# A change to a kernel

A Trainium2 kernel in raw Bass. Each change is traced through the code before it is run; then its result is given, and at the end why.

## The inputs

From the reference program:

~~~python
kernel_name = 'mk_adj_preln_d1_adj_r2_bb32ed'
_drawn_inputs = setup_inputs
def setup_inputs(seed: int=0):
    np.random.seed(seed)
    _w = jnp.asarray
    def _rec_inputs():
        import jax
        import jax.numpy as jnp
        _gk = jax.random.key(seed)
        x = -8.776e-05 + 1 * jax.random.normal(jax.random.fold_in(_gk, 1), (10000, 128), jnp.float32)
        _a = jax.random.bernoulli(jax.random.fold_in(_gk, 2), 0.0016, (10000, 10000))
        _a = jnp.logical_or(_a, jnp.eye(10000, dtype=bool))
        _af = _a.astype(jnp.float32)
        _af = _af * jax.random.uniform(jax.random.fold_in(_gk, 3), (10000, 10000), jnp.float32, 0.05, 1)
        adj = _af
        return (x, adj)
    x, adj = _rec_inputs()
    def _L0_gnn_setup():
        import jax, jax.numpy as jnp
        import numpy as np
        N_USER = 10000
        N_ITEM = 10000
        HID = 128
        key = jax.random.key(seed)
        k1, k2, k3, k4, k5, k6, k7 = jax.random.split(key, 7)
        scale = 1.0 / np.sqrt(HID)
        return {'user_feat': jax.random.normal(k1, (N_USER, HID), dtype=jnp.float32), 'item_feat': jax.random.normal(k2, (N_ITEM, HID), dtype=jnp.float32), 'adj': jax.random.uniform(k3, (N_USER, N_ITEM), dtype=jnp.float32), 'W_item': jax.random.uniform(k4, (HID, HID), dtype=jnp.float32, minval=-scale, maxval=scale), 'b_item': jax.random.uniform(k5, (HID,), dtype=jnp.float32, minval=-scale, maxval=scale), 'W_user': jax.random.uniform(k6, (HID, HID), dtype=jnp.float32, minval=-scale, maxval=scale), 'b_user': jax.random.uniform(k7, (HID,), dtype=jnp.float32, minval=-scale, maxval=scale)}
    _L0_gnn_all = _L0_gnn_setup()
    _L0_gnn_in = {k: v for k, v in _L0_gnn_all.items() if k in ('item_feat', 'W_item', 'b_item', 'W_user', 'b_user')}
    del _L0_gnn_all
    return {'x': x, 'adj': adj, 'L0_gnn_item_feat': _L0_gnn_in['item_feat'], 'L0_gnn_W_item': _L0_gnn_in['W_item'], 'L0_gnn_b_item': _L0_gnn_in['b_item'], 'L0_gnn_W_user': _L0_gnn_in['W_user'], 'L0_gnn_b_user': _L0_gnn_in['b_user']}
def setup_inputs(seed=0):
    import zlib
    import numpy as np
    out = dict(_drawn_inputs(seed))
    spreads = {}
    factors = {}
    for name, (base, spread) in spreads.items():
        noise = np.random.default_rng([zlib.crc32(name.encode()), seed]).standard_normal(out[name].shape)
        drawn = base * np.exp(spread * noise) if base else spread * noise
        out[name] = jnp.asarray(drawn.astype(out[name].dtype))
    for name, factor in factors.items():
        out[name] = (out[name] * factor).astype(out[name].dtype)
    return out
~~~

## The kernel

This version passes the check below. Parts that the changes do not touch are left out, as marked.

~~~python
from contextlib import ExitStack
import concourse.bass as bass
from concourse import mybir
P = 128
N_USER = 10000
N_ITEM = 10000
HID = 128
EPS = 1e-5
ACC_BANKS = 4
BANK_PITCH = 512
SLOT_W = ACC_BANKS * BANK_PITCH
BANK_W = 512
GROUP_W = ACC_BANKS * BANK_W
GROUPS = -(-N_USER // GROUP_W)
LAST_BANK_W = N_USER - (GROUPS * ACC_BANKS - 1) * BANK_W
BLOCK = 32
SLICES = HID // BLOCK
UNIT_BLOCKS = BANK_W // BLOCK
GROUP_BLOCKS = GROUP_W // BLOCK
WARM_BLOCKS = P // BLOCK
RING_GAP = 96
CHUNKS = N_ITEM // P
REM = N_ITEM - CHUNKS * P
A_SLOTS = 8
S_SLOTS = 4
PAIR = 2
ROWS_BLOCK = 64
REM_ROWS = 3 * REM + 2
REM_HI = 2 * REM
DMA_SCRATCH = 8192
REM_AFTER = 30
TRIO = 3
TRIOS = CHUNKS // TRIO
TRIO_W = TRIO * P
H_BANKS = 2
LEAD = 2
ITEM_SLOTS = 2
PIECE_TRIOS = 2
PIECES = TRIOS // PIECE_TRIOS
PIECE_W = PIECE_TRIOS * TRIO_W
PIECE_TILES = PIECE_TRIOS * TRIO
UNITS = ACC_BANKS
BODY = 12
H_REM_AT = 28
BU_AT = 24
WU_AT = 4
FREE = 1
QUARTERED = 2
HALVED = 10
ROWS_AT = 14
SMALL_AFTER = 18
PARTS = ACC_BANKS - 1
GATHERS = 2 * SLICES - 1
WARM_FIRST = 7
WARM_THEN = 4
assert 0 < LAST_BANK_W <= BANK_W <= BANK_PITCH and BANK_W % BLOCK == 0 and SLICES * BLOCK == P
assert CHUNKS % TRIO == 0 and PIECES * PIECE_TRIOS == TRIOS
assert REM_ROWS <= ROWS_BLOCK and PAIR * ROWS_BLOCK <= P and ACC_BANKS % PAIR == 0
F32 = mybir.dt.float32
F32R = mybir.dt.float32r
ALU = mybir.AluOpType
ACT = mybir.ActivationFunctionType
AX_X = mybir.AxisListType.X
SUM_EVERY = 2
NORM_EVERY = 5
REM_EVERY = 4
FIRST = {"sum": 22, "mean": 33, "centre": 34, "square": 37, "sum_squares": 38, "wide_every": 4, "eps": 55, "sqrt": 57,
         "root": 58, "norm": 59, "user": 61, "rem_round": 50, "rem_subtract": 52, "rem": 66}
LATER = {"sum": 6, "mean": 18, "centre": 19, "square": 22, "sum_squares": 23, "wide_every": 5, "eps": 44, "sqrt": 46,
         "root": 47, "norm": 50, "turned": 53, "turned_lo": 54, "user": 57, "rem_round": 38, "rem_subtract": 40, "rem": 66}
X_AT = 14
AHEAD = 2
def unit_at(c, at, every):
    k, rest = divmod(c - at, every)
    return k if rest == 0 and 0 <= k < UNITS else None
def at_of(g, step):
    return (FIRST if g == 0 else LATER)[step]
def bank_w(g, k):
    return LAST_BANK_W if g == GROUPS - 1 and k == ACC_BANKS - 1 else BANK_W
def blocks(g, k):
    return slice(k * UNIT_BLOCKS, k * UNIT_BLOCKS + -(-bank_w(g, k) // BLOCK))
def parts_of(g, c):
    if g > 0 or c >= QUARTERED + HALVED:
        return 1
    return ACC_BANKS if c < QUARTERED else ACC_BANKS // 2
def parts_before(c):
    return sum(parts_of(0, i) - 1 for i in range(c))
def group_w(g):
    return sum(bank_w(g, k) for k in range(ACC_BANKS))
def graph_layer(nc, adj_tiles, adj_rem, item_t, x_slices, x_t, w_item_and_bias, w_user_t, b_user, out_t):
    with ExitStack() as ctx:
        def sb(name, shape, dt=F32):
            return ctx.enter_context(nc.sbuf_tensor(name, shape, dt))
        def sem(name):
            return ctx.enter_context(nc.semaphore(name))
# ... lines 96 to 98 left out
        wu = sb("wu", [P, HID])
        wu_lo = nc.alloc_sbuf_tensor_at("wu_lo", [P, HID], F32R, offset=wu_at)
        wu_hi = sb("wu_hi", [P, HID], F32R)
        sb("gap", [P, RING_GAP])
        hi_ring = sb("hi_ring", [P, S_SLOTS, SLOT_W], F32R)
        h_hi = sb("h_hi", [P, CHUNKS, HID], F32R)
        h_lo = sb("h_lo", [P, CHUNKS, HID], F32R)
        ring_at = nc.sbuf_base
        a_ring = sb("a_ring", [P, A_SLOTS, SLOT_W])
        lo_ring = nc.alloc_sbuf_tensor_at("lo_ring", [P, A_SLOTS, SLOT_W], F32R, offset=ring_at)
        a_rem = sb("a_rem", [P, PAIR, BANK_W])
        rem_parts = sb("rem_parts", [P, PAIR, BANK_W], F32R)
        h_rem = sb("h_rem", [P, HID], F32R)
        bu = sb("bu", [1, HID])
        bu_hi = sb("bu_hi", [1, HID], F32R)
        bu_lo = sb("bu_lo", [1, HID], F32R)
        items_at = nc.sbuf_base
        items = sb("items", [P, ITEM_SLOTS, PIECE_W])
        turned_hi = nc.alloc_sbuf_tensor_at("turned_hi", [P, 2, BANK_W], F32R, offset=items_at)
        turned_lo = nc.alloc_sbuf_tensor_at("turned_lo", [P, BANK_W], F32R, offset=items_at + 2 * BANK_W * 4)
        items_rem = sb("items_rem", [P, REM])
        h_full = sb("h_full", [P, H_BANKS, TRIO, HID])
        h_full_rem_at = nc.sbuf_base
# ... lines 122 to 127 left out
        normed_t = sb("normed_t", [P, UNIT_BLOCKS, BLOCK])
        squares = normed_t
        stat = sb("stat", [P, 5, GROUP_BLOCKS])
        sums, var, std, inv, root = (stat[:, i, :] for i in range(5))
        banks = [[ctx.enter_context(nc.psum_tensor(f"acc{half}{k}", [P, 512], F32)) for k in range(ACC_BANKS)] for half in range(2)]
        h_banks, h_rem_bank, warm_bank = banks[1][2:4], banks[1][1], banks[1][0]
        def acc_of(g):
            return banks[g % 2]
        def columns_of(blocks_tile):
            return blocks_tile[:, :, :].rearrange("p b i -> p (b i)")
        w_item_loaded = sem("w_item_loaded")
        user_loaded = sem("user_loaded")
# ... lines 140 to 143 left out
        part_hi = sem("part_hi")
        part_lo = sem("part_lo")
# ... lines 146 to 148 left out
        rem_lo_set = sem("rem_lo_set")
# ... lines 150 to 154 left out
        turned_hi_set = sem("turned_hi_set")
        turned_lo_set = sem("turned_lo_set")
# ... lines 157 to 170 left out
        rem_set = sem("rem_set")
        hi_written = sem("hi_written")
        lo_written = sem("lo_written")
        chunk_used = [sem(f"chunk_used{s}") for s in range(S_SLOTS)]
        acc_done = sem("acc_done")
        y_ready = [sem(f"y_ready{k}") for k in range(ACC_BANKS)]
        stored = sem("stored")
        last_stored = sem("last_stored")
        rem_used = sem("rem_used")
# ... lines 180 to 190 left out
        normed_t_ready = sem("normed_t_ready")
        user_done = sem("user_done")
# ... lines 193 to 195 left out
        def _(sp):
            def load_piece(piece):
                slot = piece % ITEM_SLOTS
                if piece >= ITEM_SLOTS:
                    sp.wait_ge(h_done, PIECE_TRIOS * (piece - ITEM_SLOTS + 1))
                sp.dma_start(items[:, slot, :], item_t[:, piece * PIECE_W:(piece + 1) * PIECE_W]).then_inc(item_loaded[slot], 16)
            def load_tile(g, c):
                n = g * CHUNKS + c
                s, old = n % A_SLOTS, n - A_SLOTS
                if old >= 0:
                    sp.wait_ge(chunk_used[old % S_SLOTS], old // S_SLOTS + 1)
                sp.dma_start(a_ring[:, s, 0:group_w(g)], adj_tiles[n, :, 0:group_w(g)]).then_inc(a_loaded[s], 16)
            def load_rem(g):
                if g > 0:
                    sp.wait_ge(rem_lo_set, PAIR * g)
                for k in range(ACC_BANKS):
                    row, n = k % PAIR * ROWS_BLOCK, BANK_W
                    sp.dma_start(a_rem[row:row + REM_ROWS, k // PAIR, 0:n], adj_rem[g * ACC_BANKS + k, :, 0:n]).then_inc(rem_loaded, 16)
            def load_small():
                sp.dma_start(items_rem[:, :], item_t[:, CHUNKS * P:N_ITEM]).then_inc(item_rem_loaded, 16)
                sp.dma_start(wu[:, :], w_user_t).then_inc(user_loaded, 16)
                sp.dma_start(bu[:, :], b_user).then_inc(user_loaded, 16)
            def store(k):
                sp.wait_ge(y_ready[k], GROUPS)
                sp.dma_start(out_t[GROUPS - 1, :, k, 0:bank_w(GROUPS - 1, k)], y[:, k, 0:bank_w(GROUPS - 1, k)]).then_inc(last_stored, 16)
            sp.dma_start(items[:, 0, 0:TRIO_W], item_t[:, 0:TRIO_W]).then_inc(item_first_loaded, 16)
            load_tile(0, 0)
            sp.dma_start(items[:, 0, TRIO_W:PIECE_W], item_t[:, TRIO_W:PIECE_W]).then_inc(item_loaded[0], 16)
            load_tile(0, 1)
            load_tile(0, 2)
            load_piece(1)
            for c in range(3, A_SLOTS):
                if c == PIECE_TILES:
                    load_piece(2)
                load_tile(0, c)
            for g in range(GROUPS):
                for c in range(CHUNKS):
                    if g == 0 and c == SMALL_AFTER:
                        load_small()
                    if c == REM_AFTER:
                        load_rem(g)
                    if g == 0 and c % PIECE_TILES == 0 and 2 <= c // PIECE_TILES < PIECES - 1:
                        load_piece(c // PIECE_TILES + 1)
                    if g > 0 or c >= A_SLOTS:
                        load_tile(g, c)
            for k in range(ACC_BANKS):
                store(k)
            sp.wait_ge(last_stored, 16 * ACC_BANKS)
        @block.gpsimd
        def _(pool):
            nc.gpsimd.memset(normed_t[:, 0:WARM_BLOCKS, :], 1.0).then_inc(warm_set, 1)
            def load_rows(g, k):
                pool.dma_start(rows[:, blocks(g, k), :], x_slices[g, :, blocks(g, k), :]).then_inc(rows_loaded[k], 16)
            def load_x(g, k):
                pool.dma_start(y[:, k, 0:bank_w(g, k)], x_t[g, :, k, 0:bank_w(g, k)]).then_inc(x_loaded, 16)
            def gather(arrived):
                pool.dma_start(gathered[:, 0, :], sums[:, :]).then_inc(arrived, 16)
                for turn in range(1, SLICES):
                    at = turn * BLOCK
                    pool.dma_start(gathered[0:P - at, turn, :], sums[at:P, :]).then_inc(arrived, 16)
                    pool.dma_start(gathered[P - at:P, turn, :], sums[0:at, :]).then_inc(arrived, 16)
            def gather_sums(g):
                pool.wait_ge(summed, UNITS * (g + 1))
                gather(sums_gathered)
            def gather_squares(g):
                pool.wait_ge(mean_ready, g + 1)
                pool.wait_ge(squares_summed, UNITS * (g + 1))
                gather(squares_gathered)
# ... lines 264 to 272 left out
            for g in range(GROUPS):
# ... lines 274 to 292 left out
                if g + 1 < GROUPS:
                    for k in range(UNITS):
                        pool.wait_ge(normed_t_ready, g * UNITS + k + 1)
                        load_rows(g + 1, k)
        @block.scalar
        def _(act):
            act.dma_start(wi_bi[:, :, :], w_item_and_bias).then_inc(w_item_loaded, 16)
            def tile_there(g, c):
                n = g * CHUNKS + c
                act.wait_ge(a_loaded[n % A_SLOTS], (n // A_SLOTS + 1) * 16)
            def slot_free(g, c):
                n = g * CHUNKS + c
                if n >= S_SLOTS:
                    act.wait_ge(chunk_used[n % S_SLOTS], n // S_SLOTS)
            def round_hi(g, c):
                n, cols = g * CHUNKS + c, slice(0, group_w(g))
                tile_there(g, c)
                slot_free(g, c)
                nc.scalar.copy(hi_ring[:, n % S_SLOTS, cols], a_ring[:, n % A_SLOTS, cols]).then_inc(hi_written, 1)
            def round_part(c, part, parts):
                s, r, w = c % A_SLOTS, c % S_SLOTS, GROUP_W // parts
                if part == 0:
                    tile_there(0, c)
                    slot_free(0, c)
                cols = slice(part * w, (part + 1) * w)
                nc.scalar.copy(hi_ring[:, r, cols], a_ring[:, s, cols]).then_inc(part_hi if part < parts - 1 else hi_written, 1)
            def h_first_round_hi():
                act.wait_ge(h_first_summed, 1)
                nc.scalar.copy(h_hi[:, 0, :], h_full[:, 0, 0, :]).then_inc(h_first_hi_set, 1)
            def h_round_hi(trio):
                if trio == 0:
                    act.wait_ge(h_summed, 1)
                    nc.scalar.copy(h_hi[:, 1:TRIO, :], h_full[:, 0, 1:TRIO, :]).then_inc(h_hi_set, 1)
                    return
                act.wait_ge(h_summed, trio + 1)
                nc.scalar.copy(h_hi[:, trio * TRIO:(trio + 1) * TRIO, :], h_full[:, trio % H_BANKS, :, :]).then_inc(h_hi_set, 1)
            def h_rem_round():
                act.wait_ge(h_rem_summed, 1)
                for part in range(PAIR):
                    for at in (0, REM_HI):
                        row = part * ROWS_BLOCK + at
                        nc.scalar.copy(h_rem[row:row + REM, :], h_full_rem[:, :]).then_inc(rem_set, 1)
            def bu_round():
                act.wait_ge(user_loaded, 2 * 16)
                nc.scalar.copy(bu_hi[:, :], bu[:, :]).then_inc(bu_hi_set, 1)
            def wu_round():
                nc.scalar.copy(wu_hi[:, :], wu[:, :]).then_inc(wu_hi_set, 1)
            def left_over_round(g, part):
                if part == 0:
                    act.wait_ge(rem_loaded, (g + 1) * (16 * ACC_BANKS))
                    if g > 0:
                        act.wait_ge(rem_used, g)
                rows_p = slice(part * ROWS_BLOCK, part * ROWS_BLOCK + REM_ROWS)
                nc.scalar.copy(rem_parts[rows_p, :, :], a_rem[rows_p, :, :]).then_inc(rem_hi_set, 1)
            def turned_round(g, k):
                u, v, n = g * UNITS + k, (g - 1) * UNITS + k, bank_w(g, k)
                act.wait_ge(normed_t_ready, u + 1)
                if v >= 2:
                    act.wait_ge(user_done, u - 1)
                nc.scalar.copy(turned_hi[:, v % 2, 0:n], columns_of(normed_t)[:, 0:n]).then_inc(turned_hi_set, 1)
            def square(g, k):
                u, b = g * UNITS + k, blocks(g, k)
                n = b.stop - b.start
                act.wait_ge(centred_ready, u + 1)
                if k > 0:
                    act.wait_ge(squares_summed, u)
                elif g == 1:
                    act.wait_ge(user_done, u)
                elif g > 1:
                    act.wait_ge(turned_lo_set, u - UNITS)
                nc.scalar.activation(squares[:, 0:n, :], rows[:, b, :], ACT.Square).then_inc(squares_ready, 1)
            def root_of_var(g):
                act.wait_ge(var_ready, g + 1)
                nc.scalar.activation(std, var, ACT.Sqrt).then_inc(std_ready, 1)
            for g in range(GROUPS):
                for c in range(CHUNKS):
# ... lines 369 to 383 left out
                        bu_round()
                    if g == 0 and c == H_REM_AT + 4:
                        h_rem_round()
                    if g == 1 and c == WU_AT:
                        wu_round()
                    if c - at_of(g, "rem_round") in (0, REM_EVERY):
                        left_over_round(g, (c - at_of(g, "rem_round")) // REM_EVERY)
                    k = unit_at(c, at_of(g, "square"), at_of(g, "wide_every"))
                    if k is not None:
                        square(g, k)
                    if c == at_of(g, "sqrt"):
                        root_of_var(g)
                    k = unit_at(c, at_of(g, "turned"), NORM_EVERY) if g > 0 else None
                    if k is not None:
                        turned_round(g, k)
        @block.vector
        def _(dve):
            def subtract_lo(g, c):
                n, cols = g * CHUNKS + c, slice(0, group_w(g))
                s, r = n % A_SLOTS, n % S_SLOTS
                dve.wait_ge(hi_written, n + 1)
                nc.vector.tensor_tensor(lo_ring[:, s, cols], a_ring[:, s, cols], hi_ring[:, r, cols], ALU.subtract).then_inc(lo_written, 1)
            def subtract_part(c, part, parts):
                s, r, w = c % A_SLOTS, c % S_SLOTS, GROUP_W // parts
                if part < parts - 1:
# ... lines 409 to 412 left out
                nc.vector.tensor_tensor(lo_ring[:, s, cols], a_ring[:, s, cols], hi_ring[:, r, cols],
                                        ALU.subtract).then_inc(part_lo if part < parts - 1 else lo_written, 1)
            def h_first_add_bias():
                dve.wait_ge(h_first_done, 1)
                nc.vector.tensor_tensor(h_full[:, 0, 0, :], h_rem_bank[:, 0:HID], bi, ALU.add).then_inc(h_first_summed, 1)
            def h_first_subtract_lo():
                dve.wait_ge(h_first_hi_set, 1)
                nc.vector.tensor_tensor(h_lo[:, 0, :], h_full[:, 0, 0, :], h_hi[:, 0, :], ALU.subtract).then_inc(h_first_lo_set, 1)
# ... lines 421 to 431 left out
            def h_subtract_lo(trio):
# ... lines 433 to 437 left out
                nc.vector.tensor_tensor(h_lo[:, trio * TRIO:(trio + 1) * TRIO, :], h_full[:, trio % H_BANKS, :, :],
                                        h_hi[:, trio * TRIO:(trio + 1) * TRIO, :], ALU.subtract).then_inc(h_lo_set, 1)
            def h_rem_add_bias():
                dve.wait_ge(h_rem_done, 1)
                nc.vector.tensor_tensor(h_full_rem[:, :], h_rem_bank[0:REM, 0:HID], bi[0:REM, :], ALU.add).then_inc(h_rem_summed, 1)
            def h_rem_subtract_lo():
                dve.wait_ge(rem_set, 2 * PAIR)
                nc.vector.tensor_tensor(h_rem_lo[:, :], h_full_rem[:, :], h_rem[0:REM, :], ALU.subtract).then_inc(h_rem_lo_set, 1)
            def bu_subtract_lo():
                dve.wait_ge(bu_hi_set, 1)
                nc.vector.tensor_tensor(bu_lo[:, :], bu[:, :], bu_hi[:, :], ALU.subtract).then_inc(bu_lo_set, 1)
            def wu_subtract_lo():
                dve.wait_ge(wu_hi_set, 1)
                dve.wait_ge(user_done, UNITS)
                nc.vector.tensor_tensor(wu_lo[:, :], wu[:, :], wu_hi[:, :], ALU.subtract).then_inc(wu_lo_set, 1)
            def left_over_subtract(g, part):
                rows_p = slice(part * ROWS_BLOCK + REM_HI, part * ROWS_BLOCK + REM_HI + REM)
                dve.wait_ge(rem_hi_set, g * PAIR + part + 1)
                nc.vector.tensor_tensor(rem_parts[rows_p, :, :], a_rem[rows_p, :, :], rem_parts[rows_p, :, :],
                                        ALU.subtract).then_inc(rem_lo_set, 1)
            def turned_subtract(g, k):
                u, v, n = g * UNITS + k, (g - 1) * UNITS + k, bank_w(g, k)
                dve.wait_ge(turned_hi_set, v + 1)
                if v > 0:
                    dve.wait_ge(user_done, u)
                nc.vector.tensor_tensor(turned_lo[:, 0:n], columns_of(normed_t)[:, 0:n], turned_hi[:, v % 2, 0:n],
                                        ALU.subtract).then_inc(turned_lo_set, 1)
            def sum_rows(g, k):
                b = blocks(g, k)
                dve.wait_ge(rows_loaded[k], 16 * (g + 1))
                nc.vector.reduce_sum(sums[:, b], rows[:, b, :], AX_X).then_inc(summed, 1)
            def mean_step(g):
                n = blocks(g, UNITS - 1).stop
                dve.wait_ge(sums_gathered, GATHERS * 16 * (g + 1))
                nc.vector.reduce_sum(inv[:, 0:n], gathered[:, :, 0:n].rearrange("p s b -> p b s"), AX_X).then_inc(mean_ready, 1)
            def wide(b):
                return [P, b.stop - b.start, BLOCK]
            def centre(g, k):
                b = blocks(g, k)
                dve.wait_ge(mean_ready, g + 1)
                nc.vector.scalar_tensor_tensor(out=rows[:, b, :], in0=inv[:, b].unsqueeze(2).broadcast_to(wide(b)), scalar=-1.0 / HID,
                                               in1=rows[:, b, :], op0=ALU.mult, op1=ALU.add).then_inc(centred_ready, 1)
            def sum_squares(g, k):
                u, b = g * UNITS + k, blocks(g, k)
                n = b.stop - b.start
                dve.wait_ge(squares_ready, u + 1)
                nc.vector.reduce_sum(sums[:, b], squares[:, 0:n, :], AX_X).then_inc(squares_summed, 1)
            def add_eps(g):
                n = blocks(g, UNITS - 1).stop
                dve.wait_ge(squares_gathered, GATHERS * 16 * (g + 1))
                nc.vector.reduce_sum(root[:, 0:n], gathered[:, :, 0:n].rearrange("p s b -> p b s"), AX_X).then_inc(var_summed, 1)
                dve.wait_ge(var_summed, g + 1)
                nc.vector.tensor_scalar(var[:, 0:n], root[:, 0:n], 1.0 / HID, EPS, ALU.mult, ALU.add).then_inc(var_ready, 1)
            steps = 4
            def root_step(g):
                dve.wait_ge(std_ready, g + 1)
                nc.vector.reciprocal(inv, std).then_inc(chain, 1)
                dve.wait_ge(chain, g * steps + 1)
                nc.vector.tensor_tensor(root, inv, var, ALU.mult).then_inc(chain, 1)
                dve.wait_ge(chain, g * steps + 2)
                nc.vector.tensor_tensor(inv, root, std, ALU.add).then_inc(chain, 1)
                dve.wait_ge(chain, g * steps + 3)
                nc.vector.tensor_scalar(root, inv, 0.5, None, ALU.mult).then_inc(chain, 1)
                dve.wait_ge(chain, g * steps + 4)
                nc.vector.reciprocal(inv, root).then_inc(root_ready, 1)
            def norm(g, k):
                u, b = g * UNITS + k, blocks(g, k)
                n = b.stop - b.start
                dve.wait_ge(root_ready, g + 1)
                nc.vector.scalar_tensor_tensor(out=rows[:, b, :], in0=rows[:, b, :], scalar=0.0,
                                               in1=inv[:, b].unsqueeze(2).broadcast_to(wide(b)), op0=ALU.max,
                                               op1=ALU.mult).then_inc(normed_ready, 1)
                dve.wait_ge(normed_ready, u + 1)
                if g == 0 and k > 0:
                    dve.wait_ge(user_done, u)
                nc.vector.transpose(normed_t[:, 0:n, :], rows[:, b, :]).then_inc(normed_t_ready, 1)
            def empty(g, k):
                cols = y[:, k, 0:bank_w(g, k)]
                dve.wait_ge(x_loaded, 16 * ACC_BANKS * (g + 1))
                if k < PARTS:
                    dve.wait_ge(acc_done, g * PARTS + k + 1)
                else:
                    n = (g + 1) * CHUNKS - 1
                    dve.wait_ge(chunk_used[n % S_SLOTS], n // S_SLOTS + 1)
                nc.vector.scalar_tensor_tensor(out=cols, in0=acc_of(g)[k][:, 0:bank_w(g, k)], scalar=0.0, in1=cols,
                                               op0=ALU.max, op1=ALU.add).then_inc(y_ready[k], 1)
            dve.wait_ge(w_item_loaded, 16)
            h_first_add_bias()
            h_add_bias(0)
            for g in range(GROUPS):
                for c in range(CHUNKS):
# ... lines 529 to 562 left out
                    elif c == AHEAD:
                        empty(g - 1, 2)
                        empty(g - 1, 3)
                    if g == 1 and c == WU_AT + 1:
                        wu_subtract_lo()
                    if c - at_of(g, "rem_subtract") in (0, REM_EVERY):
                        left_over_subtract(g, (c - at_of(g, "rem_subtract")) // REM_EVERY)
# ... lines 570 to 581 left out
                    k = unit_at(c, at_of(g, "sum_squares"), at_of(g, "wide_every"))
                    if k is not None:
                        sum_squares(g, k)
                    k = unit_at(c, at_of(g, "norm"), NORM_EVERY)
                    if k is not None:
                        norm(g, k)
                    k = unit_at(c, at_of(g, "turned_lo"), NORM_EVERY) if g > 0 else None
                    if k is not None:
                        turned_subtract(g, k)
            for k in range(ACC_BANKS):
                empty(GROUPS - 1, k)
        @block.tensor
        def _(pe):
            def warm(times):
                for _ in range(times):
                    warm_in = normed_t[:, 0:WARM_BLOCKS, :].rearrange("p b i -> p (b i)")
                    nc.tensor.matmul(warm_bank[:, 0:P], warm_in, warm_in, start=True, stop=True, skip_group_check=True)
            def h_trio(trio):
                piece, part = divmod(trio, PIECE_TRIOS)
                slot, bank = piece % ITEM_SLOTS, h_banks[trio % H_BANKS]
                if trio == 0:
                    pe.wait_ge(item_first_loaded, 16)
                else:
                    pe.wait_ge(item_loaded[slot], 16 * (piece // ITEM_SLOTS + 1))
                if trio >= H_BANKS:
                    pe.wait_ge(h_summed, trio - H_BANKS + 1)
                for m in range(TRIO):
                    at = part * TRIO_W + m * P
                    out = h_rem_bank[:, 0:HID] if trio == 0 and m == 0 else bank[:, m * HID:(m + 1) * HID]
                    last = nc.tensor.matmul(out, items[:, slot, at:at + P], wi,
                                            start=(m == 0 or (trio, m) == (0, 1)), stop=True, skip_group_check=True)
                    if trio == 0 and m == 0:
                        last.then_inc(h_first_done, 1)
                last.then_inc(h_done, 1)
            def h_rem_product():
                pe.wait_ge(item_rem_loaded, 16)
                nc.tensor.matmul(h_rem_bank[0:REM, 0:HID], items_rem[:, :], wi,
                                 start=True, stop=True, skip_group_check=True).then_inc(h_rem_done, 1)
            def user_product(g, k):
                if (g, k) == (0, 0):
                    pe.wait_ge(user_loaded, 2 * 16)
                pe.wait_ge(normed_t_ready, g * UNITS + k + 1)
                columns = columns_of(normed_t)[:, 0:bank_w(g, k)]
                nc.tensor.matmul(acc_of(g)[k][:, 0:bank_w(g, k)], wu[:, :], columns, start=False, stop=False,
                                 skip_group_check=True).then_inc(user_done, 1)
            def user_parts(g, k):
                u, v, n, out = g * UNITS + k, (g - 1) * UNITS + k, bank_w(g, k), acc_of(g)[k]
                if v == 0:
                    pe.wait_ge(wu_lo_set, 1)
                pe.wait_ge(turned_hi_set, v + 1)
                nc.tensor.matmul(out[:, 0:n], wu_lo[:, :], turned_hi[:, v % 2, 0:n], start=False, stop=False, skip_group_check=True)
                nc.tensor.matmul(out[:, 0:n], wu_hi[:, :], turned_hi[:, v % 2, 0:n], start=False, stop=False, skip_group_check=True)
                pe.wait_ge(turned_lo_set, v + 1)
                nc.tensor.matmul(out[:, 0:n], wu_hi[:, :], turned_lo[:, 0:n], start=False, stop=False,
                                 skip_group_check=True).then_inc(user_done, 1)
            def left_over(g):
                if g == 0:
                    pe.wait_ge(rem_set, 2 * PAIR)
                    pe.wait_ge(rem_moved, 16 * 3 * PAIR)
                pe.wait_ge(rem_lo_set, PAIR * (g + 1))
                for k in range(ACC_BANKS):
                    row, n = k % PAIR * ROWS_BLOCK, bank_w(g, k)
                    rows_k = slice(row, row + REM_ROWS)
                    last = nc.tensor.matmul(acc_of(g)[k][:, 0:n], h_rem[rows_k, :], rem_parts[rows_k, k // PAIR, 0:n],
                                            start=False, stop=False, skip_group_check=True)
                last.then_inc(rem_used, 1)
            def tile(g, c, over=range(ACC_BANKS)):
                n, acc = g * CHUNKS + c, acc_of(g)
                s, r = n % A_SLOTS, n % S_SLOTS
                parts = parts_of(g, c)
                for k in over:
                    part, within = divmod(k, ACC_BANKS // parts)
                    if within == 0 and part < parts - 1:
                        pe.wait_ge(part_hi, parts_before(c) + part + 1)
                    elif within == 0:
                        pe.wait_ge(hi_written, n + 1)
                    if c == 0 and g > 1:
                        pe.wait_ge(y_ready[k], g - 1)
                    cols = slice(k * BANK_W, k * BANK_W + bank_w(g, k))
                    hi, lo = hi_ring[:, r, cols], lo_ring[:, s, cols]
                    nc.tensor.matmul(acc[k][:, 0:bank_w(g, k)], h_lo[:, c, :], hi, start=(c == 0), stop=False, skip_group_check=True)
                    nc.tensor.matmul(acc[k][:, 0:bank_w(g, k)], h_hi[:, c, :], hi, start=False, stop=False, skip_group_check=True)
                    if within == 0 and part < parts - 1:
                        pe.wait_ge(part_lo, parts_before(c) + part + 1)
                    elif within == 0:
                        pe.wait_ge(lo_written, n + 1)
                    last = nc.tensor.matmul(acc[k][:, 0:bank_w(g, k)], h_hi[:, c, :], lo, start=False, stop=(c == CHUNKS - 1),
                                            skip_group_check=True)
                    if k == PARTS:
                        last.then_inc(chunk_used[r], 1)
                    elif c == CHUNKS - 1:
                        last.then_inc(acc_done, 1)
            pe.wait_ge(warm_set, 1)
            warm(WARM_FIRST)
            pe.wait_ge(w_item_loaded, 16)
            h_trio(0)
            warm(WARM_THEN)
            for g in range(GROUPS):
                if g == 1:
                    pe.wait_ge(h_summed, TRIOS)
                    pe.wait_ge(h_rem_summed, 1)
                for c in range(CHUNKS):
                    if g == 0:
# ... lines 685 to 690 left out
                                h_trio(c // TRIO + LEAD + part)
                        if c == H_REM_AT:
                            h_rem_product()
                    k = unit_at(c, at_of(g, "user"), NORM_EVERY)
                    if k is not None and g == 0:
                        user_product(g, k)
                    elif k is not None:
                        user_parts(g, k)
                    if c == at_of(g, "rem"):
                        left_over(g)
                    if g == 0 and c == 0:
                        pe.wait_ge(h_first_lo_set, 1)
                    elif g == 0 and (c == 1 or c % TRIO == 0):
                        pe.wait_ge(h_lo_set, c // TRIO + 1)
                    if g < GROUPS - 1 or c < CHUNKS - 2:
                        tile(g, c)
            for c in (CHUNKS - 2, CHUNKS - 1):
                tile(GROUPS - 1, c, range(PARTS))
            for c in (CHUNKS - 2, CHUNKS - 1):
                tile(GROUPS - 1, c, range(PARTS, ACC_BANKS))
def kernel(x, adj, L0_gnn_item_feat, L0_gnn_W_item, L0_gnn_b_item, L0_gnn_W_user, L0_gnn_b_user):
    import numpy as np
    import concourse.bacc as bacc
    from concourse.bass_utils import run_bass_kernel_spmd
    x, adj = np.asarray(x), np.asarray(adj)
    full = CHUNKS * P
    tiles = np.zeros((GROUPS * GROUP_W, CHUNKS, P), np.float32)
    tiles[:N_USER] = adj[:, :full].reshape(N_USER, CHUNKS, P)
    left = np.zeros((GROUPS * GROUP_W, REM), np.float32)
    left[:N_USER] = adj[:, full:]
    left_rows = np.ones((GROUPS * ACC_BANKS, REM_ROWS, BANK_W), np.float32)
    for part in range(3):
        left_rows[:, part * REM:(part + 1) * REM] = left.reshape(GROUPS * ACC_BANKS, BANK_W, REM).transpose(0, 2, 1)
    x_padded = np.zeros((GROUPS * GROUP_W, HID), np.float32)
    x_padded[:N_USER] = x
    arrays = {
        "adj_tiles": tiles.reshape(GROUPS, GROUP_W, CHUNKS, P).transpose(0, 2, 3, 1).reshape(GROUPS * CHUNKS, P, GROUP_W),
        "adj_rem": left_rows,
        "item_t": np.asarray(L0_gnn_item_feat).T,
        "x_slices": x_padded.reshape(GROUPS, GROUP_BLOCKS, BLOCK, SLICES, BLOCK).transpose(0, 3, 2, 1, 4).reshape(GROUPS, P, GROUP_BLOCKS, BLOCK),
        "x_t": x_padded.reshape(GROUPS, ACC_BANKS, BANK_W, HID).transpose(0, 3, 1, 2),
        "w_item_and_bias": np.stack([np.asarray(L0_gnn_W_item).T, np.tile(np.asarray(L0_gnn_b_item).reshape(1, HID), (P, 1))], axis=1),
        "w_user_t": np.asarray(L0_gnn_W_user).T,
        "b_user": np.asarray(L0_gnn_b_user).reshape(1, HID),
    }
    nc = bacc.Bacc("TRN2", target_bir_lowering=False, num_devices=1, dynamic_dma_scratch_size=DMA_SCRATCH)
    given, args = {}, []
    for name, a in arrays.items():
        a = np.ascontiguousarray(a)
        given[f"in_{name}"] = a
        args.append(nc.dram_tensor(f"in_{name}", a.shape, mybir.dt.from_np(a.dtype), kind="ExternalInput").ap())
    out_t = nc.dram_tensor("out_t", (GROUPS, HID, ACC_BANKS, BANK_W), F32, kind="ExternalOutput").ap()
    graph_layer(nc, *args, out_t)
    r = run_bass_kernel_spmd(nc, [given], core_ids=[0])
    return np.ascontiguousarray(r.results[0]["out_t"].transpose(0, 2, 3, 1).reshape(GROUPS * GROUP_W, HID)[:N_USER])
~~~

## The check

Each version is built for the chip and then run in the instruction-level simulator with its race detector on. The run must end, and the outputs must be finite and agree with the reference within bounds. A version can fail by a data race, a semaphore race, a deadlock, NaN or inf, wrong values, a read of memory that it has not written, or a refusal by the build. The simulator fills memory that was never written with NaN and refuses most reads of bytes that still belong to an earlier tile.

## Change 1, to the kernel above

~~~diff
--- before.py
+++ after.py
@@ -43,7 +43,7 @@
 BODY = 12
 H_REM_AT = 28
 BU_AT = 24
-WU_AT = 4
+WU_AT = 38
 FREE = 1
 QUARTERED = 2
 HALVED = 10
@@ -53,6 +53,7 @@
 GATHERS = 2 * SLICES - 1
 WARM_FIRST = 7
 WARM_THEN = 4
+LAST_TILES = 3
 assert 0 < LAST_BANK_W <= BANK_W <= BANK_PITCH and BANK_W % BLOCK == 0 and SLICES * BLOCK == P
 assert CHUNKS % TRIO == 0 and PIECES * PIECE_TRIOS == TRIOS
 assert REM_ROWS <= ROWS_BLOCK and PAIR * ROWS_BLOCK <= P and ACC_BANKS % PAIR == 0
@@ -62,17 +63,20 @@
 ACT = mybir.ActivationFunctionType
 AX_X = mybir.AxisListType.X
 SUM_EVERY = 2
-NORM_EVERY = 5
 REM_EVERY = 4
-FIRST = {"sum": 22, "mean": 33, "centre": 34, "square": 37, "sum_squares": 38, "wide_every": 4, "eps": 55, "sqrt": 57,
-         "root": 58, "norm": 59, "user": 61, "rem_round": 50, "rem_subtract": 52, "rem": 66}
-LATER = {"sum": 6, "mean": 18, "centre": 19, "square": 22, "sum_squares": 23, "wide_every": 5, "eps": 44, "sqrt": 46,
-         "root": 47, "norm": 50, "turned": 53, "turned_lo": 54, "user": 57, "rem_round": 38, "rem_subtract": 40, "rem": 66}
+FIRST = {"sum": 22, "mean": 33, "centre": 34, "square": 37, "sum_squares": 38, "wide_every": 4, "eps": 55, "sqrt": 57, "root": 58,
+         "norm": (59, 63, 67, 72), "turned": (61, 65, 70, 74), "turned_lo": (62, 66, 71, 75), "user": (66, 77),
+         "rem_round": 48, "rem_subtract": 50, "rem": 56}
+LATER = {"sum": 6, "mean": 18, "centre": 19, "square": 22, "sum_squares": 23, "wide_every": 5, "eps": 44, "sqrt": 46, "root": 47,
+         "norm": (52, 57, 62, 68), "turned": (55, 60, 66, 71), "turned_lo": (56, 61, 67, 72), "user": (62, 74),
+         "rem_round": 32, "rem_subtract": 35, "rem": 46}
 X_AT = 14
 AHEAD = 2
 def unit_at(c, at, every):
     k, rest = divmod(c - at, every)
     return k if rest == 0 and 0 <= k < UNITS else None
+def unit_in(c, tiles):
+    return tiles.index(c) if c in tiles else None
 def at_of(g, step):
     return (FIRST if g == 0 else LATER)[step]
 def bank_w(g, k):
@@ -106,16 +110,16 @@
         ring_at = nc.sbuf_base
         a_ring = sb("a_ring", [P, A_SLOTS, SLOT_W])
         lo_ring = nc.alloc_sbuf_tensor_at("lo_ring", [P, A_SLOTS, SLOT_W], F32R, offset=ring_at)
+        rem_at = nc.sbuf_base
         a_rem = sb("a_rem", [P, PAIR, BANK_W])
         rem_parts = sb("rem_parts", [P, PAIR, BANK_W], F32R)
+        turned_hi = nc.alloc_sbuf_tensor_at("turned_hi", [P, PAIR, BANK_W], F32R, offset=rem_at)
+        turned_lo = nc.alloc_sbuf_tensor_at("turned_lo", [P, PAIR, BANK_W], F32R, offset=rem_at + PAIR * BANK_W * 4)
         h_rem = sb("h_rem", [P, HID], F32R)
         bu = sb("bu", [1, HID])
         bu_hi = sb("bu_hi", [1, HID], F32R)
         bu_lo = sb("bu_lo", [1, HID], F32R)
-        items_at = nc.sbuf_base
         items = sb("items", [P, ITEM_SLOTS, PIECE_W])
-        turned_hi = nc.alloc_sbuf_tensor_at("turned_hi", [P, 2, BANK_W], F32R, offset=items_at)
-        turned_lo = nc.alloc_sbuf_tensor_at("turned_lo", [P, BANK_W], F32R, offset=items_at + 2 * BANK_W * 4)
         items_rem = sb("items_rem", [P, REM])
         h_full = sb("h_full", [P, H_BANKS, TRIO, HID])
         h_full_rem_at = nc.sbuf_base
@@ -171,6 +175,7 @@
         rem_set = sem("rem_set")
         hi_written = sem("hi_written")
         lo_written = sem("lo_written")
+        hi_used = [sem(f"hi_used{s}") for s in range(S_SLOTS)]
         chunk_used = [sem(f"chunk_used{s}") for s in range(S_SLOTS)]
         acc_done = sem("acc_done")
         y_ready = [sem(f"y_ready{k}") for k in range(ACC_BANKS)]
@@ -207,7 +212,7 @@
                 sp.dma_start(a_ring[:, s, 0:group_w(g)], adj_tiles[n, :, 0:group_w(g)]).then_inc(a_loaded[s], 16)
             def load_rem(g):
                 if g > 0:
-                    sp.wait_ge(rem_lo_set, PAIR * g)
+                    sp.wait_ge(user_done, UNITS * g)
                 for k in range(ACC_BANKS):
                     row, n = k % PAIR * ROWS_BLOCK, BANK_W
                     sp.dma_start(a_rem[row:row + REM_ROWS, k // PAIR, 0:n], adj_rem[g * ACC_BANKS + k, :, 0:n]).then_inc(rem_loaded, 16)
@@ -217,7 +222,7 @@
                 sp.dma_start(bu[:, :], b_user).then_inc(user_loaded, 16)
             def store(k):
                 sp.wait_ge(y_ready[k], GROUPS)
-                sp.dma_start(out_t[GROUPS - 1, :, k, 0:bank_w(GROUPS - 1, k)], y[:, k, 0:bank_w(GROUPS - 1, k)]).then_inc(last_stored, 16)
+                sp.dma_start(out_t[GROUPS - 1, :, k, 0:BANK_W], y[:, k, 0:BANK_W]).then_inc(last_stored, 16)
             sp.dma_start(items[:, 0, 0:TRIO_W], item_t[:, 0:TRIO_W]).then_inc(item_first_loaded, 16)
             load_tile(0, 0)
             sp.dma_start(items[:, 0, TRIO_W:PIECE_W], item_t[:, TRIO_W:PIECE_W]).then_inc(item_loaded[0], 16)
@@ -238,7 +243,7 @@
                         load_piece(c // PIECE_TILES + 1)
                     if g > 0 or c >= A_SLOTS:
                         load_tile(g, c)
-            for k in range(ACC_BANKS):
+            for k in range(PARTS):
                 store(k)
             sp.wait_ge(last_stored, 16 * ACC_BANKS)
         @block.gpsimd
@@ -303,7 +308,8 @@
             def slot_free(g, c):
                 n = g * CHUNKS + c
                 if n >= S_SLOTS:
-                    act.wait_ge(chunk_used[n % S_SLOTS], n // S_SLOTS)
+                    act.wait_ge(lo_written, n - S_SLOTS + 1)
+                    act.wait_ge(hi_used[n % S_SLOTS], n // S_SLOTS)
             def round_hi(g, c):
                 n, cols = g * CHUNKS + c, slice(0, group_w(g))
                 tile_there(g, c)
@@ -345,21 +351,21 @@
                 rows_p = slice(part * ROWS_BLOCK, part * ROWS_BLOCK + REM_ROWS)
                 nc.scalar.copy(rem_parts[rows_p, :, :], a_rem[rows_p, :, :]).then_inc(rem_hi_set, 1)
             def turned_round(g, k):
-                u, v, n = g * UNITS + k, (g - 1) * UNITS + k, bank_w(g, k)
+                u, n = g * UNITS + k, bank_w(g, k)
                 act.wait_ge(normed_t_ready, u + 1)
-                if v >= 2:
-                    act.wait_ge(user_done, u - 1)
-                nc.scalar.copy(turned_hi[:, v % 2, 0:n], columns_of(normed_t)[:, 0:n]).then_inc(turned_hi_set, 1)
+                if k < PAIR:
+                    act.wait_ge(rem_used, g + 1)
+                else:
+                    act.wait_ge(user_done, u - PAIR + 1)
+                nc.scalar.copy(turned_hi[:, k % PAIR, 0:n], columns_of(normed_t)[:, 0:n]).then_inc(turned_hi_set, 1)
             def square(g, k):
                 u, b = g * UNITS + k, blocks(g, k)
                 n = b.stop - b.start
                 act.wait_ge(centred_ready, u + 1)
                 if k > 0:
                     act.wait_ge(squares_summed, u)
-                elif g == 1:
-                    act.wait_ge(user_done, u)
-                elif g > 1:
-                    act.wait_ge(turned_lo_set, u - UNITS)
+                elif g > 0:
+                    act.wait_ge(turned_lo_set, u)
                 nc.scalar.activation(squares[:, 0:n, :], rows[:, b, :], ACT.Square).then_inc(squares_ready, 1)
             def root_of_var(g):
                 act.wait_ge(var_ready, g + 1)
@@ -384,7 +390,7 @@
                         bu_round()
                     if g == 0 and c == H_REM_AT + 4:
                         h_rem_round()
-                    if g == 1 and c == WU_AT:
+                    if g == 0 and c == WU_AT:
                         wu_round()
                     if c - at_of(g, "rem_round") in (0, REM_EVERY):
                         left_over_round(g, (c - at_of(g, "rem_round")) // REM_EVERY)
@@ -393,9 +399,11 @@
                         square(g, k)
                     if c == at_of(g, "sqrt"):
                         root_of_var(g)
-                    k = unit_at(c, at_of(g, "turned"), NORM_EVERY) if g > 0 else None
+                    k = unit_in(c, at_of(g, "turned"))
                     if k is not None:
                         turned_round(g, k)
+            act.wait_ge(y_ready[PARTS], GROUPS)
+            act.dma_start(out_t[GROUPS - 1, :, PARTS, 0:LAST_BANK_W], y[:, PARTS, 0:LAST_BANK_W]).then_inc(last_stored, 16)
         @block.vector
         def _(dve):
             def subtract_lo(g, c):
@@ -448,7 +456,6 @@
                 nc.vector.tensor_tensor(bu_lo[:, :], bu[:, :], bu_hi[:, :], ALU.subtract).then_inc(bu_lo_set, 1)
             def wu_subtract_lo():
                 dve.wait_ge(wu_hi_set, 1)
-                dve.wait_ge(user_done, UNITS)
                 nc.vector.tensor_tensor(wu_lo[:, :], wu[:, :], wu_hi[:, :], ALU.subtract).then_inc(wu_lo_set, 1)
             def left_over_subtract(g, part):
                 rows_p = slice(part * ROWS_BLOCK + REM_HI, part * ROWS_BLOCK + REM_HI + REM)
@@ -456,11 +463,11 @@
                 nc.vector.tensor_tensor(rem_parts[rows_p, :, :], a_rem[rows_p, :, :], rem_parts[rows_p, :, :],
                                         ALU.subtract).then_inc(rem_lo_set, 1)
             def turned_subtract(g, k):
-                u, v, n = g * UNITS + k, (g - 1) * UNITS + k, bank_w(g, k)
-                dve.wait_ge(turned_hi_set, v + 1)
-                if v > 0:
-                    dve.wait_ge(user_done, u)
-                nc.vector.tensor_tensor(turned_lo[:, 0:n], columns_of(normed_t)[:, 0:n], turned_hi[:, v % 2, 0:n],
+                u, n = g * UNITS + k, bank_w(g, k)
+                dve.wait_ge(turned_hi_set, u + 1)
+                if k >= PAIR:
+                    dve.wait_ge(user_done, u - PAIR + 1)
+                nc.vector.tensor_tensor(turned_lo[:, k % PAIR, 0:n], columns_of(normed_t)[:, 0:n], turned_hi[:, k % PAIR, 0:n],
                                         ALU.subtract).then_inc(turned_lo_set, 1)
             def sum_rows(g, k):
                 b = blocks(g, k)
@@ -508,8 +515,6 @@
                                                in1=inv[:, b].unsqueeze(2).broadcast_to(wide(b)), op0=ALU.max,
                                                op1=ALU.mult).then_inc(normed_ready, 1)
                 dve.wait_ge(normed_ready, u + 1)
-                if g == 0 and k > 0:
-                    dve.wait_ge(user_done, u)
                 nc.vector.transpose(normed_t[:, 0:n, :], rows[:, b, :]).then_inc(normed_t_ready, 1)
             def empty(g, k):
                 cols = y[:, k, 0:bank_w(g, k)]
@@ -563,7 +568,7 @@
                     elif c == AHEAD:
                         empty(g - 1, 2)
                         empty(g - 1, 3)
-                    if g == 1 and c == WU_AT + 1:
+                    if g == 0 and c == WU_AT + 1:
                         wu_subtract_lo()
                     if c - at_of(g, "rem_subtract") in (0, REM_EVERY):
                         left_over_subtract(g, (c - at_of(g, "rem_subtract")) // REM_EVERY)
@@ -582,10 +587,10 @@
                     k = unit_at(c, at_of(g, "sum_squares"), at_of(g, "wide_every"))
                     if k is not None:
                         sum_squares(g, k)
-                    k = unit_at(c, at_of(g, "norm"), NORM_EVERY)
+                    k = unit_in(c, at_of(g, "norm"))
                     if k is not None:
                         norm(g, k)
-                    k = unit_at(c, at_of(g, "turned_lo"), NORM_EVERY) if g > 0 else None
+                    k = unit_in(c, at_of(g, "turned_lo"))
                     if k is not None:
                         turned_subtract(g, k)
             for k in range(ACC_BANKS):
@@ -617,22 +622,15 @@
                 pe.wait_ge(item_rem_loaded, 16)
                 nc.tensor.matmul(h_rem_bank[0:REM, 0:HID], items_rem[:, :], wi,
                                  start=True, stop=True, skip_group_check=True).then_inc(h_rem_done, 1)
-            def user_product(g, k):
-                if (g, k) == (0, 0):
-                    pe.wait_ge(user_loaded, 2 * 16)
-                pe.wait_ge(normed_t_ready, g * UNITS + k + 1)
-                columns = columns_of(normed_t)[:, 0:bank_w(g, k)]
-                nc.tensor.matmul(acc_of(g)[k][:, 0:bank_w(g, k)], wu[:, :], columns, start=False, stop=False,
-                                 skip_group_check=True).then_inc(user_done, 1)
             def user_parts(g, k):
-                u, v, n, out = g * UNITS + k, (g - 1) * UNITS + k, bank_w(g, k), acc_of(g)[k]
-                if v == 0:
+                u, n, out = g * UNITS + k, bank_w(g, k), acc_of(g)[k]
+                if u == 0:
                     pe.wait_ge(wu_lo_set, 1)
-                pe.wait_ge(turned_hi_set, v + 1)
-                nc.tensor.matmul(out[:, 0:n], wu_lo[:, :], turned_hi[:, v % 2, 0:n], start=False, stop=False, skip_group_check=True)
-                nc.tensor.matmul(out[:, 0:n], wu_hi[:, :], turned_hi[:, v % 2, 0:n], start=False, stop=False, skip_group_check=True)
-                pe.wait_ge(turned_lo_set, v + 1)
-                nc.tensor.matmul(out[:, 0:n], wu_hi[:, :], turned_lo[:, 0:n], start=False, stop=False,
+                pe.wait_ge(turned_hi_set, u + 1)
+                nc.tensor.matmul(out[:, 0:n], wu_lo[:, :], turned_hi[:, k % PAIR, 0:n], start=False, stop=False, skip_group_check=True)
+                nc.tensor.matmul(out[:, 0:n], wu_hi[:, :], turned_hi[:, k % PAIR, 0:n], start=False, stop=False, skip_group_check=True)
+                pe.wait_ge(turned_lo_set, u + 1)
+                nc.tensor.matmul(out[:, 0:n], wu_hi[:, :], turned_lo[:, k % PAIR, 0:n], start=False, stop=False,
                                  skip_group_check=True).then_inc(user_done, 1)
             def left_over(g):
                 if g == 0:
@@ -649,7 +647,7 @@
                 n, acc = g * CHUNKS + c, acc_of(g)
                 s, r = n % A_SLOTS, n % S_SLOTS
                 parts = parts_of(g, c)
-                for k in over:
+                def of_rounded(k):
                     part, within = divmod(k, ACC_BANKS // parts)
                     if within == 0 and part < parts - 1:
                         pe.wait_ge(part_hi, parts_before(c) + part + 1)
@@ -657,20 +655,33 @@
                         pe.wait_ge(hi_written, n + 1)
                     if c == 0 and g > 1:
                         pe.wait_ge(y_ready[k], g - 1)
-                    cols = slice(k * BANK_W, k * BANK_W + bank_w(g, k))
-                    hi, lo = hi_ring[:, r, cols], lo_ring[:, s, cols]
-                    nc.tensor.matmul(acc[k][:, 0:bank_w(g, k)], h_lo[:, c, :], hi, start=(c == 0), stop=False, skip_group_check=True)
-                    nc.tensor.matmul(acc[k][:, 0:bank_w(g, k)], h_hi[:, c, :], hi, start=False, stop=False, skip_group_check=True)
+                    hi, out = hi_ring[:, r, k * BANK_W:k * BANK_W + bank_w(g, k)], acc[k][:, 0:bank_w(g, k)]
+                    nc.tensor.matmul(out, h_lo[:, c, :], hi, start=(c == 0), stop=False, skip_group_check=True)
+                    last = nc.tensor.matmul(out, h_hi[:, c, :], hi, start=False, stop=False, skip_group_check=True)
+                    if k == PARTS:
+                        last.then_inc(hi_used[r], 1)
+                def of_remainder(k):
+                    part, within = divmod(k, ACC_BANKS // parts)
                     if within == 0 and part < parts - 1:
                         pe.wait_ge(part_lo, parts_before(c) + part + 1)
                     elif within == 0:
                         pe.wait_ge(lo_written, n + 1)
+                    lo = lo_ring[:, s, k * BANK_W:k * BANK_W + bank_w(g, k)]
                     last = nc.tensor.matmul(acc[k][:, 0:bank_w(g, k)], h_hi[:, c, :], lo, start=False, stop=(c == CHUNKS - 1),
                                             skip_group_check=True)
                     if k == PARTS:
                         last.then_inc(chunk_used[r], 1)
                     elif c == CHUNKS - 1:
                         last.then_inc(acc_done, 1)
+                if g < GROUPS - 1:
+                    for k in over:
+                        of_rounded(k)
+                    for k in over:
+                        of_remainder(k)
+                else:
+                    for k in over:
+                        of_rounded(k)
+                        of_remainder(k)
             pe.wait_ge(warm_set, 1)
             warm(WARM_FIRST)
             pe.wait_ge(w_item_loaded, 16)
@@ -691,22 +702,21 @@
                                 h_trio(c // TRIO + LEAD + part)
                         if c == H_REM_AT:
                             h_rem_product()
-                    k = unit_at(c, at_of(g, "user"), NORM_EVERY)
-                    if k is not None and g == 0:
-                        user_product(g, k)
-                    elif k is not None:
-                        user_parts(g, k)
+                    pair = unit_in(c, at_of(g, "user"))
+                    if pair is not None:
+                        for k in range(pair * PAIR, (pair + 1) * PAIR):
+                            user_parts(g, k)
                     if c == at_of(g, "rem"):
                         left_over(g)
                     if g == 0 and c == 0:
                         pe.wait_ge(h_first_lo_set, 1)
                     elif g == 0 and (c == 1 or c % TRIO == 0):
                         pe.wait_ge(h_lo_set, c // TRIO + 1)
-                    if g < GROUPS - 1 or c < CHUNKS - 2:
+                    if g < GROUPS - 1 or c < CHUNKS - LAST_TILES:
                         tile(g, c)
-            for c in (CHUNKS - 2, CHUNKS - 1):
+            for c in range(CHUNKS - LAST_TILES, CHUNKS):
                 tile(GROUPS - 1, c, range(PARTS))
-            for c in (CHUNKS - 2, CHUNKS - 1):
+            for c in range(CHUNKS - LAST_TILES, CHUNKS):
                 tile(GROUPS - 1, c, range(PARTS, ACC_BANKS))
 def kernel(x, adj, L0_gnn_item_feat, L0_gnn_W_item, L0_gnn_b_item, L0_gnn_W_user, L0_gnn_b_user):
     import numpy as np
~~~

### Trace

1. Hunks in order.
- Constants: `WU_AT` goes 4→38 and `LAST_TILES = 3` is new. `FIRST` and `LATER` gain tuples for norm, turned, turned_lo and user, and the rem steps come earlier. `unit_in` is new.
- SBUF: `turned_hi` moves from `items` onto `a_rem`. `turned_lo` grows to two slots and moves onto `rem_parts`.
- `hi_used[4]` is new.
- SP: `load_rem` waits on `user_done`, and `store` handles banks 0..2 only.
- ACT: `slot_free` waits on `lo_written` and `hi_used`. `turned_round`, `square` and `wu_round` (now g=0) change, and bank 3's store is added.
- DVE: `wu_subtract_lo` and `norm` lose `user_done` waits, and `turned_subtract` is re-indexed.
- PE: `user_product` is gone and `user_parts` runs for all g, in pairs. `tile` is split into `of_rounded` and `of_remainder`. The last three tiles of the last group are split by bank.

2. Sizes. CHUNKS=78, REM=16, REM_ROWS=50, TRIOS=26, GROUPS=5, GROUP_W=2048, LAST_BANK_W=10000-19*512=272. `a_rem` and `rem_parts` are each [128,2,512] fp32, 4096 bytes per partition. `turned_hi` at `rem_at` fills exactly `a_rem`, and `turned_lo` at `rem_at + 4096` fills exactly `rem_parts`. Nothing else is overlapped and the total does not grow. Lines 122 to 127 are left out, and no printed line still uses `items_at`.

3. Can `turned_hi` overwrite `a_rem` while it is still needed? Its readers are `left_over_round` (ACT) and `left_over_subtract` (DVE). `turned_round` with k<2 does `act.wait_ge(rem_used, g + 1)`. `rem_used` comes from the last matmul of `left_over(g)`, which waited `rem_lo_set` ≥ 2(g+1), and each subtract waited `rem_hi_set`. All readers are done. The four left_over matmuls read `rem_parts`, and the Trainium skill's TensorE page says that matmuls complete in program order, so the last increment covers all four. `turned_lo` is written only after `turned_hi_set`, hence also after `rem_used`.

4. The reverse direction: `load_rem(g)` writes `a_rem` over group g-1's `turned_hi`. It waits `user_done` ≥ 4g, so user_parts(g-1,3) has ended. That product waited `turned_lo_set`, so DVE's read of `turned_hi` has ended too. `left_over_round(g)` writes `rem_parts` over `turned_lo` after `rem_loaded` ≥ 64(g+1), four DMAs of 16 per group. That chain starts at the same `user_done`. Closed.

5. Slot reuse inside a group. Unit u uses slot k%2. For k=2, g=0, ACT and DVE wait `user_done` ≥ 1, so unit 0's product is done; for k=3, ≥ 2. For g=4, k=3, u=19: ≥ 18, so unit 17 is done. The index is right. In the last unit n=272, while the transpose gives 9 blocks = 288 columns, so every read column is written.

6. `normed_t` after the removed wait. The readers of its transposed columns are now ACT `turned_round` and DVE `turned_subtract`. DVE order for g=0: norm 59, lo 62, norm 63, lo 66, norm 67, lo 71, norm 72, lo 75. For later groups: 52, 56, 57, 61, 62, 67, 68, 72. Each `turned_subtract(k)` waits `turned_hi_set` ≥ u+1, so ACT's read is over before the next norm on DVE, whose queue is strict FIFO. PE no longer reads `normed_t` after the warm matmuls. `square(g,0)` for g>0 writes it after `turned_lo_set` ≥ 4g, the last reader of group g-1. No overlap remains.

7. `wu` and `wu_lo`. Does dropping `user_done` expose a reader of `wu`? PE's `wu[:, :]` operand went with `user_product`, leaving ACT's copy and the DVE subtract. `wu_subtract_lo` waits `wu_hi_set`. Was `wu` loaded? `bu_round` waits `user_loaded` ≥ 32, both small loads, and its call stands above `wu_round` in ACT's loop. The exact condition is on left-out lines, with BU_AT=24 against 38. SP issues the load at c=18. The definition of `wu_at` is also left out; the printed name and place put `wu_lo` on `wu`. First use by PE: `u == 0` waits `wu_lo_set`, which also orders `wu_hi` through DVE's wait.

8. `slot_free`. For tile n, hi slot n%4 was last used by tile n-4, read by PE (hi matmuls) and DVE (subtract). `lo_written` ≥ n-3 means that subtract n-4 is complete. `hi_used[n%4]` ≥ n//4: tile n-4 raises it to (n-4)//4+1 = n//4. Example n=10: slot 2, value 2, raised by tiles 2 and 6. Quartered tiles: the last part increments `lo_written`, and earlier parts precede it on the FIFO DVE queue, so their reads are finished as well. Parts of `subtract_part` are left out, but the increment line is printed. Bank 3's second hi matmul is the last hi read of the tile in either order.

9. `lo_ring` shares `a_ring`. `load_tile` still waits `chunk_used` of tile n-8, incremented at bank 3's remainder matmul. In `of_remainder` order, banks 0..3 precede it. In the tail, tiles 75..77 run banks 0..2 first and bank 3 later, still last per tile.

10. Does the tail deadlock? Tiles n=387..389 sit in hi slots 3, 0, 1. Their `hi_used` needs come from 383, 384 and 385, all run in full in the main loop. Loads need `chunk_used` up to 381. PE can finish all three tiles for banks 0..2. `acc_done` reaches 15 in bank order 0, 1, 2, and bank 3's empty waits `chunk_used[1]` ≥ 98, tile 389's own increment.

11. Circular waits around the new schedule. g=0: PE at 66 needs `turned_lo_set` ≥ 2 (DVE at 66), which needs ACT at 65, which needs `rem_used` 1 (PE at 56). ACT at 70 needs PE at 66; DVE at 71 likewise. PE at 77 needs DVE at 75 and ACT at 74. If DVE or ACT must first round tiles 66 to 68, those need hi slots of tiles 62 to 64, already used. Later groups: PE 62 needs DVE 61 and ACT 60; ACT 66 needs PE 62; PE 74 needs DVE 72. `left_over` at 56 needs subtract at 54, and at 46 needs 39. SP at c=30 of group g needs PE at 74 or 77 of g-1, whose tiles are already loaded. The rounding waits are implied by the old `chunk_used`, so they add no edge. The `rem_moved` wait comes ten tiles earlier; move_rem_weights is left out, and its printed consumers put no new wait on it. No cycle.

12. PSUM. In `of_rounded`, `start=(c == 0)` falls on the first matmul of each bank, before every other write of that group. user_parts and left_over come at c>0 with start=False. Each bank clears only its own bits, so interleaving four banks is harmless. For g>1, `y_ready[k]` ≥ g-1 precedes each bank's first write. DVE empties g-1's half, the opposite four banks.

13. Arithmetic. g=0 now adds lo·hi + hi·hi + hi·lo in place of the fp32 product, the same three terms later groups had. Each of the 20 units is produced once, pairs (0,1) and (2,3).

14. Stores. SP sends banks 0..2 at full width 512, which `bank_w(4,k)` equals. ACT waits `y_ready[3]` ≥ 5 and sends 272 columns. `last_stored` has four increments of 16 from two queues, and the only wait is for the full 64, so no subset can meet it. ACT may issue plain DMAs.

15. Forecast. No fault follows from the printed lines. The riskiest new access is `turned_hi` written over `a_rem`, closed by `act.wait_ge(rem_used, g + 1)`, with the way back closed by `sp.wait_ge(user_done, UNITS * g)`. The residual risk lies in the left-out loop bodies. A pass is expected.

Verdict before the run: it passes the check (chance of passing: 88 in 100).

### Result

The version passed the check. It also gave the right result on a Trainium2 chip.

## Why change 1 passed

A near version failed with a data race:

~~~text
RaceCondition: Single-core race (core 0)
WRITE(hi_ring) without proper synchronization with prior op READ(hi_ring) which is DVE instruction #24, but this WRITE is only synchronized with DVE instructions through #23.
Prior Instruction I-2556 : DVE TensorTensor wait:S[part_hi]>=10 out=[dt.float32r@lo_ring_50_set+10240:[[16384, 128], [1, 1024]]] in=[dt.float32@a_ring_set+10240:[[16384, 128], [1, 1024]], dt.float32r@hi_ring_set+2048:[[8192, 128], [1, 1024]]] op=AluOpType.subtract  update:S[part_lo]++1
[cut]
~~~

From that version to this one:

~~~diff
--- before.py
+++ after.py
@@ -309,4 +309,5 @@
                 n = g * CHUNKS + c
                 if n >= S_SLOTS:
+                    act.wait_ge(lo_written, n - S_SLOTS + 1)
                     act.wait_ge(hi_used[n % S_SLOTS], n // S_SLOTS)
             def round_hi(g, c):
~~~

The change lets ACT refill a `hi_ring` slot once `hi_used` has counted PE's two hi products, before PE's remainder product. In every group but the last, PE issues all of a tile's hi products after `hi_written` (or `part_hi`) and before any wait on that tile's `lo_written` or `part_lo`. DVE also reads the slot in the subtraction, and there nothing in `hi_used` says that this read is over. The old `chunk_used` did cover it, because the remainder product waits `lo_written`.

`act.wait_ge(lo_written, n - S_SLOTS + 1)` restores the cover. The near version lacks only this line, and its message names a WRITE of `hi_ring` against an earlier DVE read. That read waits `part_hi` ≥ 10. With `parts_before(5)` = 9, it is part 0 of tile 5: `a_ring` slot 5 (offset 10240 = 5·2048) and `hi_ring` slot 1 (2048), 1024 columns.

The message does not name the writer; it is likely ACT's copy for tile 9, also slot 1. In the passing version tile 9 waits `lo_written` ≥ 6, which only tile 5's last part reaches. Part 0 precedes it on the DVE queue, strict FIFO by the Trainium skill's PSUM page. The rule comes from the code and the message: a slot with two readers on different engines needs both finished before it is rewritten.

The trace in hindsight. Step 8 decided it: it named both readers of a `hi_ring` slot, PE and DVE, and closed the DVE one with `lo_written` ≥ n-3, covering the earlier parts by DVE's FIFO order. The near run shows exactly that read unprotected when the wait is absent. Step 15 picked `turned_hi` over `a_rem` as the riskiest access; no run removes `act.wait_ge(rem_used, g + 1)`, so that ranking is not run. Step 7 rested partly on left-out lines, the placement of `bu_round` and `wu_at`; step 8 touched `subtract_part`, and step 11 `move_rem_weights`. The pass shows that these raised no fault in the check, and the chip run gave the right result.

To carry over. When a slot's release moves from a late consumer's semaphore to an earlier one, list every engine that reads the slot and check that the new waits still cover each reader which the old semaphore covered only indirectly.
